# A change to a kernel

A Trainium2 kernel in raw Bass. Each change is traced through the code before it is run; then its result is given, and at the end why.

## The inputs

The reference program's inputs, by name, type and shape:

~~~text
L0_attn_a_x: float32 [16, 256, 128]
L0_attn_a_Wq: float32 [128, 128]
L0_attn_a_bq: float32 [128]
L0_attn_a_Wk: float32 [128, 128]
L0_attn_a_bk: float32 [128]
L0_attn_a_Wv: float32 [128, 128]
L0_attn_a_bv: float32 [128]
L0_attn_a_W1: float32 [128, 128]
L0_attn_a_b1: float32 [128]
L0_attn_a_W2: float32 [512, 128]
L0_attn_a_b2: float32 [512]
L0_attn_a_W3: float32 [128, 512]
L0_attn_a_b3: float32 [128]
L0_attn_b_Wq: float32 [128, 128]
L0_attn_b_bq: float32 [128]
L0_attn_b_Wk: float32 [2, 128, 128]
L0_attn_b_bk: float32 [2, 128]
L0_attn_b_Wv: float32 [2, 128, 128]
L0_attn_b_bv: float32 [2, 128]
L0_attn_b_Wo: float32 [128, 128]
L0_attn_b_bo: float32 [128]
L0_attn_b_ln_g: float32 [128]
L0_attn_b_ln_b: float32 [128]
L0_ffn_router_w: float32 [8, 128]
L0_ffn_w1: float32 [8, 512, 128]
L0_ffn_w2: float32 [8, 128, 512]
L1_attn_a_in_proj_w: float32 [512, 128]
L1_attn_a_conv_w: float32 [256, 1, 4]
L1_attn_a_x_proj_w: float32 [96, 256]
L1_attn_a_dt_proj_w: float32 [256, 64]
L1_attn_a_dt_proj_b: float32 [256]
L1_attn_a_A_log: float32 [256, 16]
L1_attn_a_D: float32 [256]
L1_attn_a_out_proj_w: float32 [128, 256]
L1_attn_b_W_qkv: float32 [128, 384]
L1_attn_b_W_proj: float32 [128, 128]
L1_attn_b_b_proj: float32 [128]
L1_attn_b_lambda_q1: float32 [4]
L1_attn_b_lambda_k1: float32 [4]
L1_attn_b_lambda_q2: float32 [4]
L1_attn_b_lambda_k2: float32 [4]
L1_attn_b_subln_w: float32 [8]
L1_ffn_Wg: float32 [128, 8]
L1_ffn_W1: float32 [8, 128, 256]
L1_ffn_W2: float32 [8, 256, 128]
L2_attn_a_W_in: float32 [512, 128]
L2_attn_a_W_x: float32 [34, 256]
L2_attn_a_W_dt: float32 [256, 1]
L2_attn_a_b_dt: float32 [256]
L2_attn_a_A_log: float32 [256, 16]
L2_attn_a_B_bias: float32 [16]
L2_attn_a_C_bias: float32 [16]
L2_attn_a_B_norm_w: float32 [16]
L2_attn_a_C_norm_w: float32 [16]
L2_attn_a_rope_freqs: float32 [8]
L2_attn_a_D: float32 [256]
L2_attn_a_W_out: float32 [128, 256]
L2_attn_b_W_Q: float32 [128, 1024]
L2_attn_b_W_K: float32 [128, 1024]
L2_attn_b_W_V: float32 [128, 1024]
L2_attn_b_gn_weight: float32 [128]
L2_attn_b_gn_bias: float32 [128]
L2_ffn_signatures_raw: float32 [64, 128]
L2_ffn_knot_values: float32 [8]
L2_ffn_temperature: float32 [1]
L2_ffn_compress_w1: float32 [128, 32]
L2_ffn_compress_b1: float32 [32]
L2_ffn_compress_w2: float32 [32, 2]
L2_ffn_compress_b2: float32 [2]
L2_ffn_spline_w1: float32 [64, 2, 16]
L2_ffn_spline_b1: float32 [64, 16]
L2_ffn_spline_w2: float32 [64, 16, 1]
L2_ffn_spline_b2: float32 [64, 1]
L2_ffn_directions: float32 [64, 128]
L2_ffn_norm_gamma: float32 [128]
L2_ffn_norm_beta: float32 [128]
L2_ffn_output_scale: float32 [1]
L3_attn_a_q_w: float32 [128, 128]
L3_attn_a_kv_w: float32 [16, 128]
L3_attn_a_proj_w: float32 [128, 128]
L3_attn_a_proj_b: float32 [128]
L3_attn_b_Wq: float32 [128, 128]
L3_attn_b_bq: float32 [128]
L3_attn_b_Wk: float32 [128, 128]
L3_attn_b_bk: float32 [128]
L3_attn_b_Wv: float32 [128, 128]
L3_attn_b_bv: float32 [128]
L3_attn_b_Wo: float32 [128, 128]
L3_attn_b_bo: float32 [128]
L3_attn_b_g1: float32 [128]
L3_attn_b_be1: float32 [128]
L3_attn_b_W1: float32 [128, 512]
L3_attn_b_b1: float32 [512]
L3_attn_b_W2: float32 [512, 128]
L3_attn_b_b2: float32 [128]
L3_attn_b_g2: float32 [128]
L3_attn_b_be2: float32 [128]
L3_ffn_router_w: float32 [8, 128]
L3_ffn_router_b: float32 [8]
L3_ffn_w1: float32 [8, 1024, 128]
L3_ffn_b1: float32 [8, 1024]
L3_ffn_w2: float32 [8, 128, 512]
L3_ffn_b2: float32 [8, 128]
~~~

## The kernel

This version passes the check below. Parts that the changes do not touch are left out, as marked.

~~~python
from contextlib import ExitStack
import numpy as np
import concourse.bass as bass
from concourse import mybir
F32 = mybir.dt.float32
BF16 = mybir.dt.bfloat16
U32 = mybir.dt.uint32
I32 = mybir.dt.int32
ALU = mybir.AluOpType
ACT = mybir.ActivationFunctionType
AX = mybir.AxisListType
P = 128
BATCH, SEQ, D = 16, 256, 128
TOKENS = BATCH * SEQ
TILES = TOKENS // P
GT = 4
GROUP = GT * P
GROUPS = TILES // GT
BPG = GROUP // SEQ
TPB = SEQ // P
LN_EPS = 1e-5
class Scope:
# ... lines 23 to 30 left out
    def sb(self, name, shape, dt=F32):
        return self.stack.enter_context(self.nc.sbuf_tensor(f"{self.name}_{name}", shape, dt))
    def ps(self, name, shape, dt=F32):
        return self.stack.enter_context(self.nc.psum_tensor(f"{self.name}_{name}", shape, dt))
    def two(self, name, shape):
        return [self.sb(f"{name}{m}", shape) for m in range(2)]
    def two_ps(self, name, shape):
        return [self.ps(f"{name}{m}", shape) for m in range(2)]
    def sem(self, name):
        self.sems.append(self.stack.enter_context(self.nc.semaphore(f"{self.name}_{name}")))
        return self.sems[-1]
    def clear(self):
        for sem in self.sems:
# ... lines 44 to 47 left out
class Core:
    def __init__(self, nc, dram):
        self.nc, self.dram = nc, dram
        self.stack = ExitStack()
        self.bufs = {}
        self.loads_started = 0
    def keep(self, name, shape, dt=F32):
        self.bufs[name] = self.stack.enter_context(self.nc.sbuf_tensor(name, shape, dt))
        return self.bufs[name]
def flat(ap):
    return ap.rearrange("p a n -> p (a n)")
def tile(buf, t):
    return flat(buf[:, bass.ds(t, 1), :])
def load_all(nc, k, weights):
    with Scope(nc, "load") as s:
        loaded, cleared = s.sem("loaded"), s.sem("cleared")
# ... lines 64 to 66 left out
        def _(sp):
            n = 0
            sp.dma_start(k.X[:], k.dram["x"]).then_inc(loaded, 16)
            for name in weights:
                sp.dma_start(k.bufs[name][:], k.dram[name]).then_inc(loaded, 16)
# ... lines 72 to 80 left out
        def _(dve):
            nc.vector.memset(k.PICK[:], 0.0).then_inc(cleared, 1)
            nc.vector.memset(k.ones[:], 1.0)
            nc.vector.memset(k.ones_row[:], 1.0)
def start_expert_load(nc, k, step):
    k.loads_started += 2
    layer = step[:2].upper()
    with Scope(nc, f"{step}_load{k.loads_started}") as s:
        block = s.block()
        @block.sync
        def _(sp):
            for buf, name in ((k.up, "w1"), (k.down, "w2")):
                src = k.dram[f"{layer}_ffn_{name}"]
                sp.dma_start(buf[:, 0:src.shape[1]], src).then_inc(k.weights_landed, 16)
# ... lines 95 to 112 left out
def layer_norm(nc, k, name, project=None, n_out=0, keep_rows=False, loads=(), keep_cols=True):
    with Scope(nc, name) as s:
# ... lines 115 to 121 left out
        turned = [s.ps(f"turned{i}", [P, GROUP]) for i in range(2)]
        proj = [s.ps(f"proj{i}", [P, 512]) for i in range(2)]
# ... lines 124 to 131 left out
        def _(sp):
            for buf, src, loaded in loads:
                sp.dma_start(buf, src).then_inc(loaded, 16)
        @block.vector
        def _(dve):
# ... lines 137 to 153 left out
            with dve.Fori(0, GROUPS // 2) as pair:
# ... lines 155 to 165 left out
        if keep_rows:
            @block.gpsimd
            def _(pool):
                pool.sem_inc(rows_kept, 2)
                with pool.Fori(0, GROUPS // 2) as pair:
# ... lines 171 to 174 left out
        def _(pe):
            pe.sem_inc(rows_free, 2)
            with pe.Fori(0, GROUPS // 2) as pair:
                g = pair * 2
                for i in range(2):
                    pe.wait_ge(rows_ready, g + (i + 1))
                    pe.wait_ge(turned_free, g + (i + 1))
                    for j in range(GT):
                        last = nc.tensor.transpose(turned[i][:, j * P:(j + 1) * P], rows[i][:, j, :], k.ident[:])
# ... lines 184 to 195 left out
        def _(act):
# ... lines 197 to 199 left out
            with act.Fori(0, GROUPS // 2) as pair:
                g = pair * 2
                for i in range(2):
                    act.wait_ge(turned_ready, g + (i + 1))
                    act.sem_inc(rows_free, 1)
                    xnt = k.XNT[:, bass.ds(g * GROUP + i * GROUP, GROUP)]
                    if project is not None:
                        copied = nc.scalar.copy(cols[i][:], turned[i][:])
                        copied.then_inc(cols_ready if keep_cols else turned_free, 1)
                    if keep_cols:
                        nc.scalar.copy(xnt, turned[i][:]).then_inc(turned_free, 1)
                if project is not None:
                    for i in range(2):
# ... lines 213 to 234 stand in the diff
        shifted = s.sb("shifted", [P, TILES, 8])
        e = s.sb("e", [P, TILES, 8])
        keep = k.KEEP
        top = s.sb("top", [P, TILES])
        total = s.sb("total", [P, TILES])
        shift_ready, exp_ready = s.sem("shift_ready"), s.sem("exp_ready")
        block = s.block()
        logits = k.LOG[:, :, 0:8]
        def per_tile(ap):
            return ap.rearrange("p (t a) -> p t a", a=1).to_broadcast([P, TILES, 8])
        @block.vector
        def _(dve):
            if bias is not None:
                nc.vector.tensor_tensor(logits, logits, bias[:].rearrange("p (a e) -> p a e", a=1)
# ... lines 249 to 257 stand in the diff
                nc.vector.tensor_tensor(e[:], e[:], keep[:], ALU.mult)
                dve.drain()
            nc.vector.tensor_reduce(total[:], e[:], AX.X, ALU.add)
            dve.drain()
            nc.vector.reciprocal(total[:], total[:])
            dve.drain()
# ... lines 264 to 270 stand in the diff
            act.wait_ge(shift_ready, 1)
            nc.scalar.activation(e[:], shifted[:], ACT.Exp).then_inc(exp_ready, 1)
def sparse_experts(nc, k, name, consts, choices, up_chunks, chunks, gated=False):
    HT = TILES // 2
    per_group = 10 if choices == 2 else 12
    NH = -(-(choices * HT + 7) // per_group) * per_group
    NT, NG = 2 * NH, 2 * NH // per_group
    UP = up_chunks * P
    before, carry, carry8, steps, tile_no = (consts[f"c_{n}"] for n in ("before", "carry16", "carry8", "steps", "tile_no"))
    with Scope(nc, name) as s:
        mask, incl, pos = s.sb("mask", [P, 2, 8, HT]), s.sb("incl", [P, 2, 8, HT]), s.sb("pos", [P, 2, 8, HT])
        reach, tiles, ends, base = s.sb("reach", [P, 16, HT]), s.sb("tiles", [P, 16]), s.sb("ends", [P, 16]), s.sb("base", [P, 16])
        high, low, total = s.sb("high", [P, TILES]), s.sb("low", [P, TILES]), s.sb("total", [P, TILES])
        slots = s.sb("slots", [P, 2, TILES], U32)
        own = s.sb("own", [P, 2, NH, 7])
        expert, expert_no = s.sb("expert", [P, NT]), s.sb("expert_no", [P, NT], U32)
        hit, gates = s.sb("hit", [P, 2, HT, 8]), s.sb("gates", [P, 2, TILES])
        grouped = lambda buf: buf.rearrange("p (j d) -> p j d", d=D)
        xin = [grouped(k.XNT[:, i * 12 * D:(i * 12 + per_group) * D]) for i in range(2)]
        yout = [grouped(flat(buf[:])[:, 0:per_group * D]) for buf in (k.LOG, k.PICK)]
# ... lines 291 to 295 left out
        if gated:
            biases = k.bufs["L3_ffn_b1"]
# ... lines 298 to 301 left out
        turned, down = s.two_ps("turned", [P, P]), s.two_ps("down", [P, D])
# ... lines 303 to 305 left out
        ranks = [s.ps(f"ranks{i}", [P, 256]) for i in range(2)] if not gated else [flat(up[i][:])[:, 0:256] for i in range(2)]
        ranks = [buf[:, 0:256] for buf in ranks]
# ... lines 308 to 313 left out
        turned_up, xt_ready, w1_ready, up_ready, shifted, silu_ready, hid_ready, down_ready, y_ready, added = (s.sem(n) for n in (
            "turned_up", "xt_ready", "w1_ready", "up_ready", "shifted", "silu_ready", "hid_ready", "down_ready", "y_ready", "added"))
# ... lines 316 to 332 left out
        def _(dve):
# ... lines 334 to 337 left out
            line = lambda buf: buf[:].rearrange("p h e t -> p (h e t)")
            nc.vector.tensor_tensor_scan(line(incl), carry[:], tile_ps, 0.0, ALU.mult, ALU.add)
            dve.drain()
            counts = incl[:].rearrange("p h e t -> p (h e) t")[:, :, HT - 1:HT].to_broadcast([P, 16, HT])
            nc.vector.tensor_tensor(reach[:], counts, steps[:].rearrange("p (a n) -> p a n", a=1).to_broadcast([P, 16, HT]), ALU.is_gt)
            nc.vector.tensor_tensor(line(pos), line(incl), tile_ps, ALU.subtract)
            dve.drain()
            nc.vector.tensor_reduce(tiles[:], reach[:], AX.X, ALU.add)
# ... lines 346 to 351 left out
            nc.vector.tensor_scalar(base[:], base[:], float(P), None, ALU.mult)
            dve.drain()
            by_expert = pos[:].rearrange("p h e t -> p (h e) t")
            nc.vector.tensor_tensor(by_expert, by_expert, base[:].rearrange("p (n a) -> p n a", a=1).to_broadcast([P, 16, HT]), ALU.add)
# ... lines 356 to 359 left out
            nc.vector.tensor_reduce(half_of(high[:]), by_token, AX.X, ALU.max)
            if choices == 2:
                nc.vector.tensor_reduce(half_of(total[:]), by_token, AX.X, ALU.add)
                dve.drain()
                nc.vector.tensor_tensor(low[:], total[:], high[:], ALU.subtract)
# ... lines 365 to 370 left out
            last_tile = ends[:].rearrange("p (h a e) -> p h a e", h=2, a=1)[:, :, :, 0:7].to_broadcast([P, 2, NH, 7])
            nc.vector.tensor_tensor(own[:], last_tile, tile_no[:, 0:NH].rearrange("p (h j e) -> p h j e", h=1, e=1).to_broadcast([P, 2, NH, 7]), ALU.is_le)
            dve.drain()
            nc.vector.tensor_reduce(expert[:].rearrange("p (h j) -> p h j", h=2), own[:], AX.X, ALU.add)
            dve.drain()
            nc.vector.tensor_copy(expert_no[:], expert[:]).then_inc(experts_ready, 1)
            gate = k.GATE[:].rearrange("p (h t) e -> p h t e", h=2)
            if choices == 2:
                for c, chosen in enumerate((low, high)):
                    nc.vector.tensor_tensor(hit[:], by_token, half_of(chosen[:]).rearrange("p h (t a) -> p h t a", a=1).to_broadcast([P, 2, HT, 8]), ALU.is_equal)
# ... lines 381 to 383 left out
                    nc.vector.tensor_reduce(half_of(gates[:, c, :]), hit[:], AX.X, ALU.add)
                    dve.drain()
            else:
                nc.vector.tensor_reduce(gates[:, 0, :], k.GATE[:], AX.X, ALU.add)
                dve.drain()
            def take_xt(j):
                dve.wait_ge(turned_up, j + 1)
                since(dve, up_ready, j - 2)
                nc.vector.tensor_copy(xt[j % 3][:], turned[j % 2][:]).then_inc(xt_ready, 1)
            def shift(j):
# ... lines 394 to 396 left out
                for n, (to, came) in enumerate(((shifted_b, up_b), (shifted_a, up))):
                    bias = biases[:, bass.ds(first + (1 - n) * chunks, chunks)].rearrange("p (c a) -> p c a", a=1).to_broadcast([P, chunks, P])
# ... lines 399 to 436 left out
        def _(act):
# ... lines 438 to 443 left out
            if gated:
                act.wait_ge(gates_up, 1)
                for h in range(2):
                    last = nc.scalar.copy(gates_t[:, h, :], turned[h][:])
# ... lines 448 to 467 left out
        def _(pool):
            if gated:
                nc.gpsimd.tensor_tensor(spread[:],
                                        k.bufs["L3_ffn_b2"][:].rearrange("p (a d) -> p a d", a=1).to_broadcast([P, HT, D]),
                                        k.bufs["c_own_tile"][:].rearrange("p (t a) -> p t a", a=1).to_broadcast([P, HT, D]),
# ... lines 473 to 488 left out
        def _(sp):
            def rows(bufs, g):
                h, g = divmod(g, NG // 2)
                return bufs[h][g * per_group * P:(g + 1) * per_group * P, :].rearrange("(j p) d -> p j d", p=P)
            def load(g):
                h = g // (NG // 2)
                sp.wait_ge(sent[h], 16 * (sent_start + choices * HT))
                since(sp, turned_up, (g - 1) * per_group)
# ... lines 497 to 505 left out
        def _(pe):
# ... lines 507 to 509 left out
            nc.tensor.matmul(ranks[1], k.ones[:], mask[:].rearrange("p h e t -> p (h e t)"), start=True, stop=True).then_inc(ranked, 1)
            if gated:
                for h in range(2):
                    last = nc.tensor.transpose(turned[h][:], k.GATE[:, h * HT:(h + 1) * HT, :].rearrange("p t e -> p (t e)"), k.ident[:])
# ... lines 514 to 524 left out
            def turn(j):
# ... lines 526 to 529 left out
                nc.tensor.transpose(turned[j % 2][:], xin[g % 2][:, i, :], k.ident[:]).then_inc(turned_up, 1)
# ... lines 531 to 558 left out
def sparse_consts(nc, k, s):
    landed = s.sem("consts_landed")
    shapes = [("c_before", [P, P]), ("c_carry16", [P, 256]), ("c_carry8", [P, 16]), ("c_steps", [P, 16]), ("c_tile_no", [P, 40])]
    bufs = {n: s.sb(n, shape) for n, shape in shapes}
    bufs["landed"], bufs["loads"] = landed, 16 * len(shapes)
    return bufs, [(bufs[n][:], k.dram[n], landed) for n, _ in shapes]
def l0_ffn(nc, k, name):
    with Scope(nc, name) as s:
        consts, loads = sparse_consts(nc, k, s)
        layer_norm(nc, k, name + "_ln", k.bufs["L0_ffn_router"], 8, keep_rows=True, loads=loads, keep_cols=False)
        softmax8(nc, k, name + "_gate", False)
        sparse_experts(nc, k, name + "_ffn", consts, 2, 4, 4)
def l3_ffn(nc, k, name):
    with Scope(nc, name) as s:
        consts, loads = sparse_consts(nc, k, s)
        layer_norm(nc, k, name + "_ln", k.bufs["L3_ffn_router"], 8, keep_rows=True, loads=loads, keep_cols=False)
        softmax8(nc, k, name + "_gate", True, k.bufs["L3_ffn_rb"])
# ... lines 576 to 595 stand in the diff
            return ap.rearrange("p (a t) -> p a t", a=1).to_broadcast([P, 8, TILES])
        def by_token(ap):
# ... lines 598 to 632 stand in the diff
            dve.drain()
            nc.vector.tensor_tensor(rank[:].rearrange("p e t -> p (e t)"), rank[:].rearrange("p e t -> p (e t)"), ties_tile[:], ALU.subtract)
            dve.drain()
            nc.vector.tensor_tensor(rank[:].rearrange("p e t -> p (e t)"), rank[:].rearrange("p e t -> p (e t)"), ties_before[:], ALU.add)
            dve.drain()
            nc.vector.tensor_tensor(cmp[:], rank[:], over_tiles(room[:]), ALU.is_lt)
            dve.drain()
            nc.vector.tensor_tensor(cmp[:], cmp[:], tie[:], ALU.mult)
            dve.drain()
            nc.vector.tensor_tensor(claim[:], claim[:], cmp[:], ALU.add)
            dve.drain()
            nc.vector.tensor_reduce(some[:], by_token(claim[:]), AX.X, ALU.max)
# ... lines 645 to 654 left out
            nc.vector.tensor_reduce(some[:], by_token(q[:]), AX.X, ALU.max)
            dve.drain()
            nc.vector.tensor_tensor(cmp[:], q[:], over_experts(some[:]), ALU.is_equal)
            dve.drain()
            nc.vector.tensor_tensor(cmp[:], cmp[:], weight[:], ALU.mult)
            dve.drain()
            nc.vector.tensor_reduce(some[:], by_token(cmp[:]), AX.X, ALU.max)
            dve.drain()
            nc.vector.tensor_tensor(cmp[:], cmp[:], over_experts(some[:]), ALU.is_equal)
            dve.drain()
            nc.vector.tensor_tensor(k.GATE[:], by_token(cmp[:]), by_token(p[:]), ALU.mult)
# ... lines 666 to 676 stand in the diff
            nc.tensor.matmul(ties_tile[:], k.ones[:], ties, start=True, stop=True).then_inc(ranked, 1)
def l1_ffn(nc, k, name):
    with Scope(nc, name) as s:
        consts, loads = sparse_consts(nc, k, s)
        layer_norm(nc, k, name + "_ln", k.bufs["L1_ffn_router"], 8, keep_rows=True, loads=loads, keep_cols=False)
        softmax8(nc, k, name + "_probs", None)
        claim_by_capacity(nc, k, name + "_claim")
        sparse_experts(nc, k, name + "_ffn", consts, 1, 2, 2)
# ... lines 685 to 691 left out
def per_row(ap, n):
    return ap.rearrange("p (m a) -> p m a", a=1).to_broadcast([P, ap.shape[1], n])
def l0_attn_a(nc, k, name):
    PAIRS = BATCH // 2
    with Scope(nc, name) as s:
# ... lines 697 to 699 left out
        loaded = s.sem("loaded")
        layer_norm(nc, k, name + "_ln", loads=[(w[n][:], k.dram[n], loaded) for n, _ in names])
# ... lines 702 to 706 left out
        proj, h2_ps = s.ps("proj", [P, TPB, 512]), s.ps("h2_ps", [P, 4, SEQ])
# ... lines 708 to 713 left out
        rooted, unit, turned, qk_ready = s.sem("rooted"), s.sem("unit"), s.sem("turned"), s.sem("qk_ready")
# ... lines 715 to 718 left out
        def over_phases(engine, step):
            step(0, None)
            with engine.Fori(0, PAIRS - 1) as pair:
# ... lines 722 to 727 left out
        def _(pe):
# ... lines 729 to 734 left out
            def turn(u, m):
                pe.wait_ge(unit, u + 1)
                for i in range(2):
                    for t in range(TPB):
                        last = nc.tensor.transpose(qkt_ps[m][:, i, t * P:(t + 1) * P], qkv[m][:, t, i * D:(i + 1) * D], k.ident[:])
                last.then_inc(turned, 1)
# ... lines 741 to 745 left out
            def mix(u, m):
                since(pe, mixed, u - m)
                pe.wait_ge(exped, u + 1)
                for kt in range(TPB):
                    nc.tensor.matmul(den_ps[m], k.ones[:], e[m][:, kt, :], start=(kt == 0), stop=(kt == TPB - 1))
# ... lines 751 to 801 left out
        def _(act):
# ... lines 803 to 807 left out
            def keep_qk(u, m):
                act.wait_ge(turned, u + 1)
# ... lines 810 to 844 left out
        def _(dve):
            def add_bias(u, m):
                dve.wait_ge(projected, u + 1)
                nc.vector.tensor_tensor(qkv[m][:], proj[:, :, 0:3 * D],
                                        w["L0a_bqkv"][:].rearrange("p (a n) -> p a n", a=1).to_broadcast([P, TPB, 3 * D]), ALU.add).then_inc(biased, 1)
# ... lines 850 to 852 left out
                nc.vector.tensor_reduce(norm[m][:], sq[m][:].rearrange("p t (i d) -> p (t i) d", d=D), AX.X, ALU.add).then_inc(squared, 1)
# ... lines 854 to 890 left out
def l0_attn_b(nc, k, name):
# ... lines 892 to 894 left out
    with Scope(nc, name) as s:
# ... lines 896 to 898 left out
        loaded = s.sem("loaded")
# ... lines 900 to 1026 left out
        def _(dve):
# ... lines 1028 to 1034 left out
            def square(u, m):
# ... lines 1036 to 1040 left out
                nc.vector.tensor_reduce(norm[m][:], sq[m][:].rearrange("p t (h d) -> p (t h) d", d=HD), AX.X, ALU.add).then_inc(squared, 1)
# ... lines 1042 to 1095 left out
def l3_attn_b(nc, k, name):
    HD, CH = 8, 4
    PAIRS = BATCH // 2
    with Scope(nc, name) as s:
# ... lines 1100 to 1104 left out
        loaded = s.sem("loaded")
# ... lines 1106 to 1276 left out
        def _(dve):
# ... lines 1278 to 1286 left out
            def square(u, m):
# ... lines 1288 to 1292 left out
                nc.vector.tensor_reduce(norm[m][:], sq[m][:].rearrange("p t (h d) -> p (t h) d", d=HD), AX.X, ALU.add).then_inc(squared, 1)
# ... lines 1294 to 1347 left out
def l3_attn_a(nc, k, name):
    H, HD, WIN = 16, 8, 32
# ... lines 1350 to 1352 left out
    with Scope(nc, name) as s:
# ... lines 1354 to 1356 left out
        loaded = s.sem("loaded")
# ... lines 1358 to 1361 left out
        p, top, den = s.two("p", [P, TPB * H, WIN]), s.sb("top", [P, TPB * H]), s.two("den", [P, TPB * H])
# ... lines 1363 to 1367 left out
        exped, turned, pt_ready, o_up, o_ready = s.sem("exped"), s.sem("turned"), s.sem("pt_ready"), s.sem("o_up"), s.sem("o_ready")
# ... lines 1369 to 1385 left out
        def _(pe):
            def turn_probs(u, m):
# ... lines 1388 to 1392 left out
                last.then_inc(turned, 1)
# ... lines 1394 to 1469 left out
        def _(act):
# ... lines 1471 to 1480 left out
            def step(i, par):
                if has(i):
                    act.wait_ge(turned, i + 1)
# ... lines 1484 to 1498 left out
        def _(dve):
# ... lines 1500 to 1505 left out
            def shift(u, m):
# ... lines 1507 to 1510 left out
                nc.vector.tensor_tensor(p[m][:], scores, per_row(top[:], WIN), ALU.subtract).then_inc(shifted, 1)
# ... lines 1512 to 1543 left out
ED, CHH, NST = 256, 2, 16
# ... lines 1545 to 1549 left out
        self.rest = s.sb("rest", [96, GROUP])
# ... lines 1551 to 1644 left out
def l1_attn_a(nc, k, name):
    R, TAPS = 64, 4
    with Scope(nc, name) as s:
# ... lines 1648 to 1651 left out
        loaded = s.sem("loaded")
# ... lines 1653 to 1739 left out
        def _(act):
# ... lines 1741 to 1748 left out
            def keep_bc(q):
                act.wait_ge(bc_up, q + 1)
                nc.scalar.copy(dt[:], aux[0:R, 0, :])
                nc.scalar.copy(scan.rest[0:2 * NST, :], aux[R:F, 0, :]).then_inc(bc_ready, 1)
# ... lines 1753 to 1843 left out
def l2_attn_a(nc, k, name):
# ... lines 1845 to 1851 left out
    with Scope(nc, name) as s:
# ... lines 1853 to 1857 left out
        loaded = s.sem("loaded")
# ... lines 1859 to 1867 left out
        ahead = s.sb("ahead", [P, CHH, BPG, SEQ])
# ... lines 1869 to 1876 left out
        delta_ready, sum_up, v_ready, turned = s.sem("delta_ready"), s.sem("sum_up"), s.sem("v_ready"), s.sem("turned")
# ... lines 1878 to 1882 left out
        def _(pe):
# ... lines 1884 to 1906 left out
            def sum_delta_turn(q, par):
# ... lines 1908 to 1912 left out
                nc.tensor.matmul(aux[0:BC, 1, :], w["c_quarter_turn"][:], v[:], start=True, stop=True).then_inc(turned, 1)
            def move_c(q):
                nc.tensor.matmul(aux[0:P - NST, 1, :], k.ident[0:BC, NST:P], bc, start=True, stop=True).then_inc(c_up, 1)
            def sum_cb(q):
                pe.wait_ge(cb_ready, q + 1)
                nc.tensor.matmul(aux[:, 1, :], k.ones[0:NST, :], cb, start=True, stop=True).then_inc(cb_up, 1)
# ... lines 1919 to 1963 left out
        def _(pool):
            nc.gpsimd.memset(ahead[:, :, :, SEQ - 1:SEQ], 0.0).then_inc(cleared, 1)
# ... lines 1966 to 2024 left out
        def _(dve):
# ... lines 2026 to 2075 left out
            def turn_bc(q, par):
                dve.wait_ge(turned, q + 1)
# ... lines 2078 to 2083 left out
            def multiply_cb(q):
                dve.wait_ge(c_up, q + 1)
                nc.vector.tensor_tensor(cb, scan.rest[0:NST, :], aux[0:NST, 1, :], ALU.mult).then_inc(cb_ready, 1)
# ... lines 2087 to 2159 left out
        loaded = s.sem("loaded")
# ... lines 2161 to 2304 left out
def l2_ffn(nc, k, name):
    NT, NC, KN = 64, 8, 8
    NS = NC + NT
    with Scope(nc, name + "_sig") as s:
        raw, q, low = s.sb("raw", [P, NT]), s.sb("q", [P, NT]), s.sb("low", [P, NT])
        loaded = s.sem("loaded")
        block = s.block()
        @block.sync
        def _(sp):
            sp.dma_start(raw[:], k.dram["L2f_sig"]).then_inc(loaded, 16)
# ... lines 2315 to 2333 left out
    with Scope(nc, name + "_pick") as s:
# ... lines 2335 to 2340 left out
        top, own, off = s.sb("top", [P, TILES]), s.sb("own", [P, TILES, NC]), s.sb("off", [P, TILES, NC])
        q = s.sb("q", [P, TILES, NT])
        loaded, temp_ready, over_ready, used = s.sem("loaded"), s.sem("temp_ready"), s.sem("over_ready"), s.sem("used")
        block = s.block()
        @block.sync
        def _(sp):
            for n, _ in names:
                sp.dma_start(w[n][:], k.dram[n]).then_inc(loaded, 16)
# ... lines 2349 to 2408 left out
    BPG = 1
    with Scope(nc, name + "_mix") as s:
# ... lines 2411 to 2419 left out
        sp, mag = s.two("sp", [P, PT, 2, G2]), s.two("mag", [P, PT])
# ... lines 2421 to 2427 left out
        loaded, picked_ready, turned, pt_ready = s.sem("loaded"), s.sem("picked_ready"), s.sem("turned"), s.sem("pt_ready")
# ... lines 2429 to 2432 left out
        def _(sp):
            for n, _ in names:
                sp.dma_start(w[n][:], k.dram[n]).then_inc(loaded, 16)
        @block.tensor
        def _(pe):
            pe.wait_ge(loaded, 16 * len(names))
            pe.wait_ge(table_ready, 1)
            with pe.Fori(0, BATCH // RING) as turn:
                for pair in ((0, 1), (2, 3)):
                    for m in pair:
# ... lines 2443 to 2445 left out
                        nc.tensor.matmul(hid_ps[m][:, 0:SEQ], w["L2f_cw1"][:], k.XNT[:, bass.ds(u * SEQ, SEQ)], start=True, stop=True).then_inc(turned, 1)
# ... lines 2447 to 2461 left out
        def _(act):
            act.wait_ge(loaded, 16 * len(names))
            act.sem_inc(rows_used, 2)
            with act.Fori(0, BATCH // RING) as turn:
                for pair in ((0, 1), (2, 3)):
# ... lines 2467 to 2470 left out
                    for m in pair:
                        u = turn * RING + m
                        act.wait_ge(turned, u + 1)
# ... lines 2474 to 2497 left out
        def _(dve):
            def over_tiles(ap):
                return ap[:].rearrange("p (a n) -> p a n", a=1).to_broadcast([P, PT, D])
            def mix(turn, half):
# ... lines 2502 to 2508 left out
                total = a[:, :, 0, :]
# ... lines 2510 to 2553 left out
def l1_attn_b(nc, k, name):
# ... lines 2555 to 2561 left out
    with Scope(nc, name) as s:
# ... lines 2563 to 2565 left out
        loaded = s.sem("loaded")
# ... lines 2567 to 2575 left out
        rest = [flat(buf[:]) for buf in e[H - 2:]]
        top = [s.sb(f"top{i}", [P, TPB, 2, H // 2]) for i in range(2)]
# ... lines 2578 to 2595 left out
        o_up, mixed_ready, turned, num_ready = s.sem("o_up"), s.sem("mixed_ready"), s.sem("turned"), s.sem("num_ready")
# ... lines 2597 to 2615 left out
        def _(sp):
# ... lines 2617 to 2626 left out
            def load(u):
                b, i = divmod(u, 2)
                for rows, buf in zip(stacked, (qr[u % RING], kr[u % RING])):
                    for par in range(2):
                        src = rows[:, i * H + par:(i + 1) * H:2, b * SEQ:(b + 1) * SEQ]
                        sp.dma_start(buf[par * 64:par * 64 + ROWS, :, :], src).then_inc(landed[u % RING], 16)
# ... lines 2633 to 2639 left out
            for buf in kr:
                for r in (FIRST_TOP, 64 + FIRST_TOP):
                    for i in range(2):
                        sp.dma_start(buf[r:r + 3, i * 4:i * 4 + 4, :], e[i][0:3, :, :].bitcast(BF16)).then_inc(ones_in, 16)
# ... lines 2644 to 2663 left out
        def _(pe):
# ... lines 2665 to 2713 left out
            def turn_mixed(turn, n, c):
# ... lines 2715 to 2717 left out
                last.then_inc(turned, 1)
# ... lines 2719 to 2803 left out
        def _(act):
# ... lines 2805 to 2818 left out
            def keep_num(turn, n, c):
                act.wait_ge(turned, (turn * RING + n) * NG + (c + 1))
# ... lines 2821 to 2863 left out
        def _(pool):
            nc.gpsimd.memset(minus[:], -0.5)
            for c in range(len(PREP)):
# ... lines 2867 to 2869 left out
                nc.gpsimd.tensor_tensor(lo[c], rest[c % 2], mid[c], ALU.subtract).then_inc(lo_ready, 1)
# ... lines 2871 to 2894 left out
            def norm_heads(b):
# ... lines 2896 to 2901 left out
                nc.gpsimd.tensor_tensor(by_tile, by_tile, sub[:].rearrange("p (a n) -> p a n", a=1).to_broadcast([P, TPB, D]), ALU.mult).then_inc(o_ready, 1)
# ... lines 2903 to 2923 left out
        def _(dve):
            for buf in (*qr, *kr):
                for r in (32, 96):
                    nc.vector.memset(buf[r:r + 32, :, :], 0.0)
            nc.vector.memset(e[0][0:3, :, :].bitcast(BF16), 1.0)
            nc.vector.memset(e[1][0:3, :, :].bitcast(BF16), 1.0).then_inc(ones_ready, 1)
            for buf in vx:
                nc.vector.memset(buf[:], 0.0)
# ... lines 2932 to 2934 left out
            nc.vector.tensor_scalar(sub[:].rearrange("p (h d) -> p h d", h=H),
                                    w["L1b_sub"][:].rearrange("p (a d) -> p a d", a=1).to_broadcast([P, H, VD]),
                                    1.0 - LAMBDA_INIT, None, ALU.mult)
            dve.drain()
            for buf in vx:
                nc.vector.memset(buf[:, :, :, VD:VD + 1], 1.0)
            nc.vector.tensor_reduce(lam[:], prod[:], AX.X, ALU.add).then_inc(consts_ready, 1)
# ... lines 2942 to 2945 left out
            for c in range(len(PREP)):
                dve.wait_ge(hi_ready, c + 1)
                since(dve, lo_ready, c - 1)
                nc.vector.tensor_tensor(rest[c % 2], flat(m_ps[c % 3][:]), hi[c], ALU.subtract).then_inc(rest_ready, 1)
            def keep_max(turn, n, h):
                dve.wait_ge(m_up, (turn * RING + n) * H + (h + 1))
                nc.vector.tensor_reduce(top[n % 2][:, :, h % 2, h // 2], m_ps[BANK[n * H + h]][:], AX.X, ALU.max).then_inc(max_ready, 1)
# ... lines 2953 to 2955 left out
            def mean_square(b):
                dve.wait_ge(sq_ready, b + 1)
                nc.vector.tensor_reduce(ms[:], sq, AX.X, ALU.add)
# ... lines 2959 to 2989 left out
def layouts(inp):
    a = {n: np.asarray(v) for n, v in inp.items()}
    o = {"x": a["L0_attn_a_x"].reshape(TILES, P, D).transpose(1, 0, 2), "c_ident": np.eye(P, dtype=np.float32)}
    o["L0_ffn_router"] = a["L0_ffn_router_w"].T
# ... lines 2994 to 3001 left out
    o["c_own_tile"] = np.repeat(np.eye(P // 8, dtype=np.float32), 8, axis=0)
# ... lines 3003 to 3005 left out
    o["c_before"] = np.triu(np.ones((P, P), np.float32), 1)
    o["c_not_first_tile"] = np.broadcast_to((np.arange(8 * TILES) % TILES > 0).astype(np.float32), (P, 8 * TILES))
    o["c_carry16"] = np.broadcast_to((np.arange(256) % 16 > 0).astype(np.float32), (P, 256))
    o["c_carry8"] = np.broadcast_to((np.arange(16) % 8 > 0).astype(np.float32), (P, 16))
    o["c_steps"] = np.broadcast_to(P * np.arange(16, dtype=np.float32), (P, 16))
    o["c_tile_no"] = np.broadcast_to(np.arange(40, dtype=np.float32), (P, 40))
    o["c_early_first"] = np.broadcast_to(np.repeat(8 - np.arange(8, dtype=np.float32), TILES), (P, 8 * TILES))
# ... lines 3013 to 3034 left out
    o["c_head_of_row8"] = np.repeat(np.eye(16, dtype=np.float32), 8, axis=0)
    o["c_blocks32x8"] = np.kron(np.eye(4, dtype=np.float32), np.ones((32, 8), np.float32))
    o["c_pick"] = np.tile(np.eye(32, dtype=np.float32), (3, 1))
# ... lines 3038 to 3044 left out
    wx = np.zeros((65, 256), np.float32)
# ... lines 3046 to 3052 left out
    o["c_mean16"] = np.tile(np.kron(np.eye(2, dtype=np.float32), np.ones((16, 16), np.float32) / 16), (1, 4))
    quarter = np.kron(np.array([[0, 1], [-1, 0]], np.float32), np.eye(8, dtype=np.float32))
    o["c_quarter_turn"] = np.kron(np.eye(2, dtype=np.float32), quarter)
    o["c_not_first"] = np.broadcast_to((np.arange(GROUP) % SEQ > 0).astype(np.float32), (32, GROUP))
# ... lines 3057 to 3063 left out
    inv_freq = 1.0 / 10000.0 ** (np.arange(0, 64, 2, dtype=np.float32) / 64)
    ang = np.repeat(np.arange(SEQ, dtype=np.float32)[:, None] * inv_freq[None, :], 2, axis=-1).astype(np.float32).T
    sign = np.where(np.arange(64) % 2 == 0, -1, 1).astype(np.float32)[:, None]
    o["c_cos"], o["c_sin"] = np.tile(np.cos(ang), (1, BPG)), np.tile(np.sin(ang) * sign, (1, BPG))
    diff = np.arange(SEQ)[:, None] - np.arange(SEQ)[None, :]
    decay = np.where(diff >= 0, np.float32(0.96875) ** np.maximum(diff, 0).astype(np.float32), 0).astype(np.float32)
    o["c_decay"] = np.concatenate([decay[0:P, 0:P], decay[P:, :]], axis=1)
    o["L2f_sig"] = a["L2_ffn_signatures_raw"].T
    o["L2f_temp"], o["L2f_knots"] = spread(a["L2_ffn_temperature"]), spread(a["L2_ffn_knot_values"])
    o["L2f_scale"] = spread(a["L2_ffn_output_scale"])
    o["L2f_cw1"], o["L2f_cb1"] = a["L2_ffn_compress_w1"], a["L2_ffn_compress_b1"].reshape(32, 1)
    o["L2f_cw2"], o["L2f_cb2"] = a["L2_ffn_compress_w2"], np.tile(a["L2_ffn_compress_b2"], TPB).reshape(1, 2 * TPB)
    table = np.concatenate([a["L2_ffn_spline_w1"].reshape(64, 32), a["L2_ffn_spline_b1"], a["L2_ffn_spline_w2"].reshape(64, 16),
                            a["L2_ffn_spline_b2"], a["L2_ffn_directions"]], axis=1)
# ... lines 3078 to 3083 stand in the diff
    o["L1b_wo"], o["L1b_bo"] = a["L1_attn_b_W_proj"], np.tile(a["L1_attn_b_b_proj"], TPB).reshape(1, TPB * D)
    o["L1b_lam"] = spread(np.concatenate([a["L1_attn_b_lambda_" + n] for n in ("q1", "q2", "k1", "k2")]))
# ... lines 3086 to 3092 stand in the diff
STEPS = {f.__name__: f for f in (l0_ffn, l3_ffn, l1_ffn, l0_attn_a, l0_attn_b,
                                l3_attn_a, l3_attn_b, l1_attn_a, l2_attn_a,
                                l1_attn_b, l2_attn_b, l2_ffn)}
PLAN = ["l0_attn_a",
        "l0_ffn",
        "l0_attn_b",
        "l0_ffn",
        "l1_attn_a",
        "l1_ffn",
# ... lines 3102 to 3111 left out
def build(nc, dram, out, plan):
    k = Core(nc, dram)
    with k.stack:
        k.X = k.keep("X", [P, TILES, D])
        k.XN = k.keep("XN", [P, TILES, D])
        k.XNT = k.keep("XNT", [P, TOKENS])
        k.LOG = k.keep("LOG", [P, TILES, 72])
        k.PICK = k.keep("PICK", [P, TILES, 64])
        k.SIG = k.keep("SIG", [P, 72])
        k.ones = k.keep("ones", [P, P])
        k.ones_row = k.keep("ones_row", [1, GROUP])
        k.GATE = k.keep("GATE", [P, TILES, 8])
        k.stats = flat(k.LOG[:])[:, 64 * TILES:70 * TILES].rearrange("p (t s) -> p t s", s=6)
        k.stats_taken = False
        k.KEEP = flat(k.PICK[:])[:, 56 * TILES:].rearrange("p (t e) -> p t e", e=8)
        k.ident = k.keep("c_ident", [P, P])
        k.up = k.keep("up", [P, max(dram[f"L{i}_ffn_w1"].shape[1] for i in (0, 1, 3))])
        k.down = k.keep("down", [P, max(dram[f"L{i}_ffn_w2"].shape[1] for i in (0, 1, 3))])
# ... lines 3130 to 3135 left out
        for name, needed_by in RESIDENT:
            if any(p.startswith(needed_by) for p in plan):
                k.keep(name, list(dram[name].shape))
                weights.append(name)
        load_all(nc, k, weights)
        experts = [p for p in plan if p in ("l0_ffn", "l1_ffn", "l3_ffn")]
# ... lines 3142 to 3154 left out
def kernel(**inputs):
# ... lines 3156 to 3159 left out
    dram = {n: nc.dram_tensor(f"in_{n}", a.shape, mybir.dt.from_np(a.dtype), kind="ExternalInput").ap()
            for n, a in arrays.items()}
    out = nc.dram_tensor("out_x", (BATCH, SEQ, D), F32, kind="ExternalOutput").ap()
    build(nc, dram, out.rearrange("b (t p) d -> p (b t) d", p=P), PLAN)
    r = run_bass_kernel_spmd(nc, [{f"in_{n}": a for n, a in arrays.items()}], core_ids=[0])
    return r.results[0]["out_x"]
~~~

## The check

Each version is built for the chip and then run in the instruction-level simulator with its race detector on. The run must end, and the outputs must be finite and agree with the reference within bounds. A version can fail by a data race, a semaphore race, a deadlock, NaN or inf, wrong values, a read of memory that it has not written, or a refusal by the build. The simulator fills memory that was never written with NaN and refuses most reads of bytes that still belong to an earlier tile. The race detector takes semaphore waits and drains, with what follows from them, as order. Queue order serves between TensorE's matmuls and transposes, except in the row-tile case below; on another engine it does not order a compute instruction's write after an earlier compute instruction's read, whatever the distance. It also counts as data races, when nothing orders them, two engines on one PSUM bank and 32-partition quadrant, reads included; two matmuls from different row tiles of one tiling mode into one bank and quadrant; and two Pool instructions in which different Q7 cores both read or both write the same 16 partitions, the cores being counted from each operand's start partition. A wait on an engine's compute instruction covers its earlier compute instructions. Most reads of SBUF or PSUM bytes last written under another tensor's name are refused, padding included.

## Change 1, to the kernel above

~~~diff
--- before.py
+++ after.py
@@ -213,22 +213,30 @@
                         act.wait_ge(proj_ready, g + (i + 1))
                         nc.scalar.copy(k.LOG[:, bass.ds(g * GT + i * GT, GT), 0:n_out],
                                        proj[i][:, 0:GT * n_out].rearrange("p (t n) -> p t n", n=n_out)).then_inc(logits_kept, 1)
-def rank_below_two(nc, dve, s, probs, keep):
-    ahead = s.sb("ahead", [P, TILES, 8])
-    cmp = s.sb("cmp", [P, TILES, 8])
-    nc.vector.memset(ahead[:], 0.0)
-    for j in range(8):
-        pj = probs[:, :, j:j + 1]
+def keep_best_two(nc, dve, s, values, best, early, keep):
+    mark = s.sb("mark", [P, TILES, 8])
+    rest = s.sb("rest", [P, TILES, 8])
+    second = s.sb("second", [P, TILES])
+    lead = s.sb("lead", [P, TILES])
+    weight = early[:].rearrange("p (a e) -> p a e", a=1).to_broadcast([P, TILES, 8])
+    def per_tile(buf):
+        return buf[:].rearrange("p (t a) -> p t a", a=1).to_broadcast([P, TILES, 8])
+    def first_equal(held, top, out):
+        nc.vector.tensor_tensor(mark[:], held, per_tile(top), ALU.is_equal)
         dve.drain()
-        if j > 0:
-            nc.vector.tensor_tensor(cmp[:, :, 0:j], pj.to_broadcast([P, TILES, j]), probs[:, :, 0:j], ALU.is_gt)
-        if j < 7:
-            nc.vector.tensor_tensor(cmp[:, :, j + 1:8], pj.to_broadcast([P, TILES, 7 - j]), probs[:, :, j + 1:8], ALU.is_ge)
-        nc.vector.memset(cmp[:, :, j:j + 1], 0.0)
+        nc.vector.tensor_tensor(mark[:], mark[:], weight, ALU.mult)
         dve.drain()
-        nc.vector.tensor_tensor(ahead[:], ahead[:], cmp[:], ALU.add)
+        nc.vector.tensor_reduce(lead[:], mark[:], AX.X, ALU.max)
+        dve.drain()
+        nc.vector.tensor_tensor(out[:], mark[:], per_tile(lead), ALU.is_equal)
+        dve.drain()
+    first_equal(values, best, keep)
+    nc.vector.scalar_tensor_tensor(out=rest[:], in0=keep[:], scalar=-3.0e38, in1=values, op0=ALU.mult, op1=ALU.add)
     dve.drain()
-    nc.vector.tensor_scalar(keep[:], ahead[:], 2.0, None, ALU.is_lt)
+    nc.vector.tensor_reduce(second[:], rest[:], AX.X, ALU.max)
+    dve.drain()
+    first_equal(rest[:], second, mark)
+    nc.vector.tensor_tensor(keep[:], keep[:], mark[:], ALU.add)
     dve.drain()
 def softmax8(nc, k, name, top2_first, bias=None):
     with Scope(nc, name) as s:
@@ -249,9 +257,9 @@
                                         .to_broadcast([P, TILES, 8]), ALU.add)
                 dve.drain()
             nc.vector.tensor_reduce(top[:], logits, AX.X, ALU.max)
+            dve.drain()
             if top2_first:
-                rank_below_two(nc, dve, s, k.LOG[:, :, 0:8], keep)
-            dve.drain()
+                keep_best_two(nc, dve, s, logits, top, k.bufs["c_early"], keep)
             nc.vector.tensor_tensor(shifted[:], logits, per_tile(top[:]), ALU.subtract).then_inc(shift_ready, 1)
             dve.wait_ge(exp_ready, 1)
             if top2_first:
@@ -264,7 +272,9 @@
             nc.vector.tensor_tensor(k.GATE[:], e[:], per_tile(total[:]), ALU.mult)
             if top2_first is False:
                 dve.drain()
-                rank_below_two(nc, dve, s, k.GATE, keep)
+                nc.vector.tensor_reduce(top[:], k.GATE[:], AX.X, ALU.max)
+                dve.drain()
+                keep_best_two(nc, dve, s, k.GATE[:], top, k.bufs["c_early"], keep)
                 nc.vector.tensor_tensor(k.GATE[:], k.GATE[:], keep[:], ALU.mult)
         @block.scalar
         def _(act):
@@ -576,20 +586,23 @@
         sparse_experts(nc, k, name + "_ffn", consts, 2, 8, 4, gated=True)
 def claim_by_capacity(nc, k, name):
     cap = TOKENS // 8
+    BITS = 30
     with Scope(nc, name) as s:
         before, carry, weight = s.sb("before", [P, P]), s.sb("carry", [P, 8 * TILES]), s.sb("weight", [P, 8, TILES])
         p = s.sb("p", [P, 8, TILES])
-        floor, cand, bits = s.sb("floor", [P, 8], U32), s.sb("cand", [P, 3, 8], U32), s.sb("bits", [P, 3, 8], U32)
-        take, reach, counts = s.sb("take", [P, 3, 8], U32), s.sb("reach", [P, 3, 8, TILES]), s.sb("counts", [P, 3, 8])
+        floor, cand, bits = s.sb("floor", [P, 8], U32), s.sb("cand", [P, 4], U32), s.sb("bits", [P, BITS // 2, 4], U32)
+        best, taken, counts, reach = s.sb("best", [P, 1]), s.sb("taken", [P, 4]), s.sb("counts", [P, 4]), s.sb("reach", [P, 256])
+        turned, same, lines = s.sb("turned", [P, 256]), s.sb("same", [P, P]), s.sb("lines", [8, P])
         cmp, tie = s.sb("cmp", [P, 8, TILES]), s.sb("tie", [P, 8, TILES])
         rank, claim, q = s.sb("rank", [P, 8, TILES]), s.sb("claim", [P, 8, TILES]), s.sb("q", [P, 8, TILES])
         some, count, room = s.sb("some", [P, TILES]), s.sb("count", [P, 8]), s.sb("room", [P, 8])
-        totals, total = s.ps("totals", [P, 3, 8]), s.ps("total", [P, 8])
+        totals, total = s.ps("totals", [P, 4]), s.ps("total", [P, 8])
+        turned_ps, floors_ps = s.ps("turned_ps", [P, 256]), s.ps("floors_ps", [P, 8])
         ties_before, ties_tile = s.ps("ties_before", [P, 8 * TILES]), s.ps("ties_tile", [P, 8 * TILES])
         loaded, counted, totalled = s.sem("loaded"), s.sem("counted"), s.sem("totalled")
         tied, ranked = s.sem("tied"), s.sem("ranked")
+        turned_up, lined, floored = (s.sem(n) for n in ("turned_up", "lined", "floored"))
         block = s.block()
-        BITS = 30
         def over_tiles(ap):
             return ap.rearrange("p (e a) -> p e a", a=1).to_broadcast([P, 8, TILES])
         def over_experts(ap):
@@ -598,35 +611,41 @@
             return ap.rearrange("p e t -> p t e")
         @block.sync
         def _(sp):
+            sp.dma_start(same[:], k.dram["c_same_expert"]).then_inc(loaded, 16)
             sp.dma_start(before[:], k.dram["c_before"]).then_inc(loaded, 16)
             sp.dma_start(carry[:], k.dram["c_not_first_tile"]).then_inc(loaded, 16)
             sp.dma_start(weight[:].rearrange("p e t -> p (e t)"), k.dram["c_early_first"]).then_inc(loaded, 16)
         @block.vector
         def _(dve):
+            for n in range(BITS // 2):
+                for j in range(4):
+                    nc.vector.memset(bits[:, n, j:j + 1], j << (BITS - 2 * n - 2))
+            nc.vector.memset(counts[:], float(P))
+            nc.vector.memset(best[:], 0.0)
+            dve.wait_ge(turned_up, 1)
+            nc.vector.tensor_copy(turned[:], turned_ps[:])
+            dve.drain()
+            for n in range(BITS // 2):
+                nc.vector.tensor_tensor(cand[:], best[:].bitcast(U32).to_broadcast([P, 4]), bits[:, n, :], ALU.bitwise_or)
+                dve.drain()
+                for j in range(1, 4):
+                    last = nc.vector.tensor_scalar(reach[:], turned[:], cand[:, j:j + 1].bitcast(F32), None, ALU.is_ge, ALU.add, accum_out=counts[:, j:j + 1])
+                last.then_inc(counted, 1)
+                dve.wait_ge(totalled, n + 1)
+                nc.vector.scalar_tensor_tensor(out=taken[:], in0=totals[:], scalar=float(cap), in1=cand[:].bitcast(F32), op0=ALU.is_ge, op1=ALU.mult)
+                dve.drain()
+                nc.vector.tensor_reduce(best[:], taken[:], AX.X, ALU.max)
+                dve.drain()
+            nc.vector.tensor_copy(lines[:], best[0:8, 0:1].to_broadcast([8, P])).then_inc(lined, 1)
             nc.vector.tensor_copy(by_token(p[:]), k.GATE[:])
-            nc.vector.memset(floor[:], 0)
-            for j in range(3):
-                nc.vector.memset(bits[:, j, :], (j + 1) << (BITS - 2))
-            dve.drain()
-            p3 = p[:].rearrange("p (a e) t -> p a e t", a=1).to_broadcast([P, 3, 8, TILES])
-            with dve.Fori(0, BITS // 2) as b:
-                nc.vector.tensor_tensor(cand[:], floor[:].rearrange("p (a e) -> p a e", a=1).to_broadcast([P, 3, 8]), bits[:], ALU.bitwise_or)
-                dve.drain()
-                nc.vector.tensor_tensor(reach[:], p3, cand[:].bitcast(F32).rearrange("p j (e a) -> p j e a", a=1).to_broadcast([P, 3, 8, TILES]), ALU.is_ge)
-                nc.vector.tensor_scalar(bits[:], bits[:], 2, None, ALU.logical_shift_right)
-                dve.drain()
-                nc.vector.tensor_reduce(counts[:], reach[:], AX.X, ALU.add).then_inc(counted, 1)
-                dve.wait_ge(totalled, b + 1)
-                nc.vector.tensor_scalar(take[:], totals[:], float(cap), None, ALU.is_ge)
-                dve.drain()
-                for j in range(3):
-                    nc.vector.copy_predicated(floor[:], take[:, j, :], cand[:, j, :])
-                    dve.drain()
+            dve.wait_ge(floored, 1)
+            nc.vector.tensor_copy(floor[:].bitcast(F32), floors_ps[:])
+            dve.drain()
             nc.vector.tensor_tensor(claim[:], p[:], over_tiles(floor[:].bitcast(F32)), ALU.is_gt)
             nc.vector.tensor_tensor(tie[:], p[:], over_tiles(floor[:].bitcast(F32)), ALU.is_equal)
             dve.drain()
             nc.vector.tensor_reduce(count[:], claim[:], AX.X, ALU.add).then_inc(tied, 1)
-            dve.wait_ge(loaded, 48)
+            dve.wait_ge(loaded, 64)
             dve.wait_ge(ranked, 1)
             nc.vector.tensor_scalar(room[:], total[:], -1.0, float(cap), ALU.mult, ALU.add)
             nc.vector.tensor_tensor_scan(rank[:].rearrange("p e t -> p (e t)"), carry[:], ties_tile[:], 0.0, ALU.mult, ALU.add)
@@ -666,11 +685,16 @@
             nc.vector.tensor_copy(k.KEEP[:], by_token(cmp[:]))
         @block.tensor
         def _(pe):
-            with pe.Fori(0, BITS // 2) as b:
-                pe.wait_ge(counted, b + 1)
-                nc.tensor.matmul(totals[:], k.ones[:], counts[:], start=True, stop=True).then_inc(totalled, 1)
+            for h in range(2):
+                last = nc.tensor.transpose(turned_ps[:, h * P:(h + 1) * P], k.GATE[:, h * 16:(h + 1) * 16, :].rearrange("p t e -> p (t e)"), k.ident[:])
+            last.then_inc(turned_up, 1)
+            pe.wait_ge(loaded, 64)
+            for n in range(BITS // 2):
+                pe.wait_ge(counted, n + 1)
+                nc.tensor.matmul(totals[:], same[:], counts[:], start=True, stop=True).then_inc(totalled, 1)
+            pe.wait_ge(lined, 1)
+            nc.tensor.transpose(floors_ps[:], lines[:], k.ident[0:8, 0:8]).then_inc(floored, 1)
             pe.wait_ge(tied, 1)
-            pe.wait_ge(loaded, 48)
             ties = tie[:].rearrange("p e t -> p (e t)")
             nc.tensor.matmul(total[:], k.ones[:], count[:], start=True, stop=True)
             nc.tensor.matmul(ties_before[:], before[:], ties, start=True, stop=True)
@@ -3078,6 +3102,8 @@
     o["L2f_table"] = np.tile(table, (2, 1))
     o["L2f_gamma"], o["L2f_beta"] = spread(a["L2_ffn_norm_gamma"]), spread(a["L2_ffn_norm_beta"])
     o["c_first8"] = spread(8 - np.arange(8, dtype=np.float32))
+    o["c_early"] = o["c_first8"]
+    o["c_same_expert"] = np.kron(np.ones((16, 16), np.float32), np.eye(8, dtype=np.float32))
     o["c_first64"] = spread(64 - np.arange(64, dtype=np.float32))
     o["c_minus_knot"] = spread(-np.arange(8, dtype=np.float32))
     o["L1b_wqk"], o["L1b_wv"] = a["L1_attn_b_W_qkv"][:, 0:2 * D], a["L1_attn_b_W_qkv"][:, 2 * D:]
@@ -3086,7 +3112,7 @@
     o["L1b_sub"] = spread(a["L1_attn_b_subln_w"])
     o["c_heads8"] = np.kron(np.eye(16, dtype=np.float32), np.ones((8, 8), np.float32))
     return o
-RESIDENT = [("L0_ffn_router", "l0_ffn"),
+RESIDENT = [("c_early", "l"), ("L0_ffn_router", "l0_ffn"),
             ("L1_ffn_router", "l1_ffn"),
             ("L3_ffn_router", "l3_ffn"), ("L3_ffn_rb", "l3_ffn"), ("L3_ffn_b1", "l3_ffn"),
             ("L3_ffn_b2", "l3_ffn"), ("c_own_tile", "l3_ffn")]
~~~

### Trace

1. Hunks in order.
   - `rank_below_two` becomes `keep_best_two`, with new SBUF buffers `mark`, `rest`, `second`, `lead` and a new operand `early`.
   - `softmax8`: the drain after the `top` reduce moves ahead of the `if`. The False branch reduces `k.GATE` into `top`.
   - `claim_by_capacity` buffers: `cand` and `bits` change shape. New SBUF: `best`, `taken`, `turned`, `same`, `lines`. New PSUM: `turned_ps`, `floors_ps`. New semaphores: `turned_up`, `lined`, `floored`.
   - sync adds one load, so the `loaded` total goes from 48 to 64.
   - The DVE search is rewritten as 15 unrolled trips. PE gets transposes, 15 matmuls and one small transpose.
   - `layouts` adds `c_early` and `c_same_expert`. `RESIDENT` adds `c_early`.

2. Does `keep_best_two` compute the old mask? `mark` = (values == best), times weights 8 to 1. `lead` is the largest weight, so `mark == lead` holds only at the earliest maximum, and weights never reach 0. `rest = keep * -3.0e38 + values` sends that entry to about -3e38, finite in fp32, and leaves the others exact. The second pass marks the next one, and `keep + mark` gives two ones. The old rank broke ties towards the lower expert as well, by `is_gt` below j and `is_ge` above. Same mask.

3. Its hazards on DVE. Every instruction of `first_equal` is followed by a drain. In the second call `out` is `mark`, read and written element for element by one instruction, and `lead` is rewritten only after drains. `rest` is written after a drain and read after a drain. The final `dve.drain()` covers `keep` for its readers.

4. Is `best` ready, and may `top` be overwritten? `nc.vector.tensor_reduce(top...)` is now followed at once by `dve.drain()`. In the False branch the earlier reader of `top` is the `shifted` subtract. Its `shift_ready` increment leads to ACT's `exp_ready`, which DVE has waited for, and drains follow too. `k.GATE` is drained before the new reduce. Closed by those waits.

5. Is `c_early` written before its read? `("c_early", "l")` matches every plan name, so `k.keep` creates it and `load_all` loads every name in `weights`. The closing wait of `load_all` is left out. Its shape comes from `spread(8 - np.arange(8))`; the helper is not printed, but `c_first8` already uses it, and the rearrange needs [P, 8].

6. Transposes in `claim_by_capacity`. Slice h of `k.GATE` is [P, 16, 8], flattened to 128 columns t*8+e. After transposing, partition r holds expert r % 8, and `turned` is [128, 256]. `np.kron(ones(16,16), eye(8))` joins rows with equal r % 8, so 16 rows × 256 values = 4096 tokens per expert. Correct.

7. Setup on DVE. n=0 gives `j << 28`, n=7 gives `j << 14`, n=14 gives `j << 0`; the values have at most two set bits, so they are exact in fp32. `counts` starts at 128 everywhere, so column 0 totals 16 × 128 = 2048, at or above cap 512, and candidate 0 (the present `best`) is always taken. The drain after the `turned` copy follows all these memsets and comes before their readers.

8. Trips by hand. n=0: `cand` = 0, 0x10000000, 0x20000000, 0x30000000. Counts go to columns 1 to 3, `counted` = 1, PE writes `totals`, `totalled` = 1. `taken` = (total >= 512) * cand and `best` is its maximum. Multiplying by 1.0 is exact. The largest reachable pattern is 0x3FFFFFFF, so no inf or NaN arises; subnormals would need a threshold near zero, unlikely for the 512th largest of 4096 probabilities. n=7: waits are `counted` 8 and `totalled` 8. n=14: 15 and 15. The floor is the same 30-bit result as before.

9. Cross-engine hazards in the loop. PE overwrites `totals` only after `counted` n+1, issued after drains that cover DVE's read. DVE overwrites `counts` only after the `totalled` wait. `best`, `cand` and `taken` have drains between reader and next writer. No bank is touched by both engines at once.

10. Do three `tensor_scalar` instructions writing `reach[:]` with no drain between race? Nothing reads `reach`, so there is no write after a read and no read after a write; what remains is write after write on one engine. The Trainium skill states that the VectorE queue is strict FIFO, and its PSUM page separates that from sequencer-only instructions. The check's stated exception is a write after an earlier read. This stays a residual doubt, since completion of overlapping writes is not spelled out. Between trips drains intervene.

11. Operand legality. `cand[:, j:j+1].bitcast(F32)` is a [P, 1] fp32 pointer scalar. `accum_out` is fp32, with `op1` as add; its exact builder form has no printed precedent. In the `taken` instruction only `totals` is in PSUM, and the Trainium skill allows VectorE one PSUM tensor input. `bitwise_or` on U32 was used before.

12. Return of the floors. `best[0:8, 0:1]` holds experts 0 to 7 and is broadcast into `lines` [8, 128], after a drain. Transposing by `ident[0:8, 0:8]` gives [128, 8] with every row the eight floors, matching `floors_ps`. An fp32 transpose keeps the values, so the `is_equal` against `p` holds. `floor` is first written after `floored`, then drained with `p` before `claim`.

13. Remaining order. PE's read of `k.GATE` precedes `turned_up`, which DVE waits for long before rewriting `k.GATE`. Four loads × 16 = 64, and both engines wait for 64 before using `same`, `before`, `carry` or `weight`. No cycle: the first transposes need nothing from DVE; `lined` and `tied` follow in the same order on both sides.

14. Space. Six PSUM tensors of at most 1 KiB fit eight banks at one each. `reach` falls from 3072 to 1024 bytes and the new SBUF buffers are small, so there is no meaningful growth.

15. Weighing. No certain failure was found. The riskiest new access is the repeated undrained write of `reach`: nobody reads it and DVE is in order. Next is the `accum_out` form. For the values, the `totalled` wait and the drains around `best` close the search. Forecast: it should pass, with a data race on `reach` as the main alternative.

Verdict before the run: it passes the check (chance of passing: 77 in 100).

### Result

The version failed with a data race.

~~~text
RaceCondition: Single-core race (core 0)
WRITE(s5_l1_ffn_claim_reach) without proper synchronization with prior op WRITE(s5_l1_ffn_claim_reach) which is DVE instruction #1870, but this WRITE is only synchronized with DVE instructions through #1869.
Prior Instruction I-19503 : DVE TensorScalarPtr out=[dt.float32@s5_l1_ffn_claim_reach_set:[[256, 128], [1, 256]], dt.float32@s5_l1_ffn_claim_counts_set+1:[[4, 128], [1, 1]]] in=[dt.float32@s5_l1_ffn_claim_turned_set:[[256, 128], [1, 256]], dt.float32@s5_l1_ffn_claim_cand_set+1:[[4, 128], [1, 1]]] op0=AluOpType.is_ge reverse0=False op1=AluOpType.add reverse1=False apply_transpose=False is_tensor_scalar_addr=False is_scalar_tensor_tensor=False is_tensor_tensor_scan=False negate_second_output=False 
Current Instruction I-19504 : DVE TensorScalarPtr out=[dt.float32@s5_l1_ffn_claim_reach_set:[[256, 128], [1, 256]], dt.float32@s5_l1_ffn_claim_counts_set+2:[[4, 128], [1, 1]]] in=[dt.float32@s5_l1_ffn_claim_turned_set:[[256, 128], [1, 256]], dt.float32@s5_l1_ffn_claim_cand_set+2:[[4, 128], [1, 1]]] op0=AluOpType.is_ge reverse0=False op1=AluOpType.add reverse1=False apply_transpose=False is_tensor_scalar_addr=False is_scalar_tensor_tensor=False is_tensor_tensor_scan=False negate_second_output=False 
~~~

## Trying a fix

Step 10 raised this and set it aside: `s5_l1_ffn_claim_reach` is written by #1870 (I-19503, j = 1) and again by I-19504 (j = 2), which is ordered only through #1869. Overlapping writes need completion too; a drain before every j supplies it.

~~~diff
--- before.py
+++ after.py
@@ -628,6 +628,6 @@
             for n in range(BITS // 2):
                 nc.vector.tensor_tensor(cand[:], best[:].bitcast(U32).to_broadcast([P, 4]), bits[:, n, :], ALU.bitwise_or)
-                dve.drain()
                 for j in range(1, 4):
+                    dve.drain()
                     last = nc.vector.tensor_scalar(reach[:], turned[:], cand[:, j:j + 1].bitcast(F32), None, ALU.is_ge, ALU.add, accum_out=counts[:, j:j + 1])
                 last.then_inc(counted, 1)
~~~

The drain at j = 1 still orders `cand` before its readers; those at j = 2 and 3 finish each write of `reach` before the next. `counted` stays on the third instruction, so the counts 1 to 15 are unchanged, and no buffer grows. The run stopped in the first search trip, so the `accum_out` sums and the return of the floors through `lines` remain untested. They read correctly, so passing is likely. Chance of passing: 86 in 100.

The patched version passed the check.

The pass confirms that a `dve.drain()` before each j ends the race on `reach`; the patched version was not run on a chip. The patch cures the fault for the check by ordering the writes; by the code the values are the same with and without the added drains. It also bears out the `accum_out` sums and floors, which the forecast called untested. The message names no trip, but "The run stopped in the first search trip" holds by the code: the first trip already writes `reach` at j = 1 and j = 2 with nothing between.

## Why change 1 failed

The check takes drains and semaphore waits as order, and the message shows that DVE queue order did not serve for two overlapping writes, though nothing reads them. Before the change one `tensor_tensor` wrote `reach` per `Fori` trip, with drains between trips. By the code no value is harmed: the sums go to separate columns of `counts`, and any order of the unread bytes leaves the result unchanged.

On a chip. Only the checker objects to this; by the code and the pages no harm to the result on a chip follows (not run).

The trace in hindsight. Step 10 met the failing lines, asked the right question and left it as "a residual doubt". It leaned on a strict FIFO queue to order overlapping writes, and read "a write after an earlier read" as the only exception. The check names drains and semaphore waits as order and states that queue order serves between TensorE's matmuls and transposes, except in the row-tile case; it promises nothing of the kind for two DVE writes. The Trainium skill's page on VectorE adds that an instruction which is not held may start before its predecessor finishes, so FIFO issue alone does not show that the earlier write has finished.

Step 15 named this the riskiest access and the main alternative, yet forecast a pass because "nobody reads it and DVE is in order"; neither counts as order for the check.

Step 11's doubt on `accum_out` is settled: the message shows the instruction built with two outputs, and the patched version passed with it. The recounts in steps 6, 7, 8 and 14 hold: 4096 tokens per expert, a total of 2048 against 512, 15 trips, and `reach` at 3072 then 1024 bytes.

To carry over. When a change repeats a DVE instruction in a loop for its accumulator output, check that the main output, even if never read, has its own bytes in each repetition, or that a drain or a wait on the earlier instruction's semaphore stands between repetitions; this check does not take DVE queue order for two overlapping writes.
